# A change to a kernel

A Trainium2 kernel in raw Bass. Each change is traced through the code before it is run; then its result is given, and at the end why.

## The inputs

The reference program's inputs, by name, type and shape:

~~~text
x: float32 [64, 64, 128]
ctx_1024: float32 [64, 64, 128]
mask_SxS2_ik0: int32 [64, 64]
mask_Bx1x1xS2_if1: int32 [64, 1, 1, 64]
L0_xattn_sa_wq: float32 [128, 128]
L0_xattn_sa_bq: float32 [128]
L0_xattn_sa_wk: float32 [128, 128]
L0_xattn_sa_bk: float32 [128]
L0_xattn_sa_wv: float32 [128, 128]
L0_xattn_sa_bv: float32 [128]
L0_xattn_sa_wo: float32 [128, 128]
L0_xattn_sa_bo: float32 [128]
L0_xattn_ca_wq: float32 [128, 128]
L0_xattn_ca_bq: float32 [128]
L0_xattn_ca_wk: float32 [128, 128]
L0_xattn_ca_bk: float32 [128]
L0_xattn_ca_wv: float32 [128, 128]
L0_xattn_ca_bv: float32 [128]
L0_xattn_ca_wo: float32 [128, 128]
L0_xattn_ca_bo: float32 [128]
L0_xattn_ff_w1: float32 [128, 512]
L0_xattn_ff_b1: float32 [512]
L0_xattn_ff_w2: float32 [512, 128]
L0_xattn_ff_b2: float32 [128]
L0_xattn_g1: float32 [128]
L0_xattn_b1: float32 [128]
L0_xattn_g2: float32 [128]
L0_xattn_b2: float32 [128]
L0_xattn_g3: float32 [128]
L0_xattn_b3: float32 [128]
L0_ffn_ln1_g: float32 [128]
L0_ffn_ln1_b: float32 [128]
L0_ffn_ln2_g: float32 [128]
L0_ffn_ln2_b: float32 [128]
L0_ffn_mha_wq: float32 [2, 128, 16, 8]
L0_ffn_mha_bq: float32 [2, 16, 8]
L0_ffn_mha_wk: float32 [2, 128, 16, 8]
L0_ffn_mha_bk: float32 [2, 16, 8]
L0_ffn_mha_wv: float32 [2, 128, 16, 8]
L0_ffn_mha_bv: float32 [2, 16, 8]
L0_ffn_mha_wo: float32 [2, 16, 8, 128]
L0_ffn_mha_bo: float32 [2, 128]
L0_ffn_mha_rw: float32 [128, 2]
L0_ffn_mha_rb: float32 [2]
L0_ffn_ffn_rw: float32 [128, 8]
L0_ffn_ffn_rb: float32 [8]
L0_ffn_fw1: float32 [8, 128, 256]
L0_ffn_fw2: float32 [8, 256, 128]
~~~

## The kernel

This version passes the check below. Parts that the changes do not touch are left out, as marked.

~~~python
from contextlib import ExitStack
import concourse.bass as bass
from concourse import mybir
from concourse.alu_op_type import AluOpType as ALU
ACT = mybir.ActivationFunctionType
AX = mybir.AxisListType
F32 = mybir.dt.float32
BF16 = mybir.dt.bfloat16
I32 = mybir.dt.int32
P = 128
B, S, D = 64, 64, 128
H, DK = 16, 8
GB = 8
NS = 2
NIT = B // GB // NS
T = GB * S
NT = T // P
NPAIR = GB // 2
HALF = H // 2
NJJ = HALF // 2
VW = DK + 1
VB = H * VW
NFF = 512 // P
NE, NC = 8, 256 // P
NA = 4
MASKED = -(2.0 ** 30)
SCALE = float(DK) ** -0.5
ADD, SUB, MUL = ALU.add, ALU.subtract, ALU.mult
CORES = ((0, 0), (1, 0), (0, 1), (1, 1), (0, 2), (0, 3), (1, 2), (1, 3))
NP = NPAIR * len(CORES)
NSLOT = 3
POOL_CST = 8 + NS + 3 + 4 + 2 * 3 + 4 + 4 + 2 + 2
DVE_CST = 22
GAINS = (1, 2, 2, 3, 0, 0, 0)
HEAVY = ("stats", "norm", "v", "mix", "logits", "probs", "mean")
GENERAL = [f"G{i}" for i in range(7 - 2 * NSLOT)]
SLOT_BANKS = {f"X{i}": divmod(i, 2) for i in range(4)}
BANKS = GENERAL + list(SLOT_BANKS)
COPIES = {"turn": 1, "q": 1, "k": 2, "v": 4, "wo": 1, "mix": NT, "h": 1, "fo": 1, "logits": 1, "eh": 1, "eo": NT}
OUTSIDE = (1, 2, 3)
EPS = (1e-5,) * 5 + (1e-6,) * 2
class Signal:
    def __init__(self, sem, per_step, before):
        self.sem, self.per, self.before = sem, per_step, before
    def at(self, it, n):
        return it * self.per + (self.before + n)
def experts(s, of):
    units = [("eh", s, (of[0], c)) for c in range(NC)]
    for e in of:
        if e + 1 in of:
            units += [("eh", s, (e + 1, c)) for c in range(NC)]
        units.append(("eo", s, e))
    return units + [("fin", s, 0)] * (NE - 1 in of)
def schedule():
    order, banks = [], list(GENERAL)
    waiting = {"T": [], "N": []}
    def norm(s, k):
        return [("stats", s, k), None, None, ("norm", s, k)] + [("gain", s, (k, i)) for i in range(GAINS[k])]
    def kv(s, a):
        return [("k", s, a), ("v", s, a)]
    def start(s):
        return norm(s, 0) + [("turn", s, 0), ("q", s, 0), ("turn", s, 1)] + kv(s, 0)
    def after_self(s):
        return [("wo", s, 0)] + norm(s, 1) + [("turn", s, 2), ("q", s, 1)]
    def after_cross(s):
        return ([("wo", s, 1)] + norm(s, 2) + [("turn", s, 3)] + [("h", s, c) for c in range(NFF)] + [("fo", s, 0)]
                + norm(s, 3) + norm(s, 4) + norm(s, 5)
                + [("turn", s, 4), ("mean", s, 0), ("logits", s, 0), ("probs", s, 0)])
    def after_mixed(s):
        return [("mix", s, 1)] + norm(s, 6) + [("turn", s, 5), ("mean", s, 1), ("logits", s, 1), ("probs", s, 1)]
    def place(unit):
        bank = None
        if unit[0] in COPIES:
            bank = banks.pop(0)
            banks.append(bank)
        order.append((*unit, bank))
    def side(todo, heavy=True):
        if todo and todo[0] and todo[0][0] in HEAVY and not heavy:
            return
        unit = todo.pop(0) if todo else None
        if unit:
            place(unit)
            if todo and todo[0] and todo[0][0] == "gain" and unit[0] != "gain":
                place(todo.pop(0))
    def gap(chain, filler):
        assert not any(waiting.values())
        banks[:] = GENERAL + list(SLOT_BANKS)
        chain, filler = [u for u in chain if u], list(filler)
        total, n = len(filler), len(chain)
        while chain or filler:
            side(chain)
            while filler and (total - len(filler)) * n < (n - len(chain)) * total:
                side(filler)
        banks[:] = GENERAL
    def period(new, todo, late):
        t, n = (waiting[u].pop() if waiting[u] else None for u in ("T", "N"))
        if t is not None:
            order.append(("T", None, t, None))
        if n is not None:
            order.append(("N", None, n, None))
        side(todo)
        if new is not None:
            order.append(("S", 0, new, None))
        side(todo)
        if n is not None:
            order.append(("O", None, n, None))
        todo[:0] = late
        if t is not None:
            order.append(("H", None, t, None))
        if new is not None:
            order.append(("S", 1, new, None))
            waiting["T"].append(new)
        side(todo, heavy=False)
        if t is not None:
            order.append(("W", None, t, None))
            waiting["N"].append(t)
        side(todo, heavy=False)
    def core(k, early, late=()):
        todo = list(early)
        for i in range(NPAIR):
            period(NPAIR * k + i, todo, list(late) if i == 1 else [])
        return todo
    def flush(todo):
        while any(waiting.values()):
            period(None, todo, [])
    def rest(todo):
        for unit in todo:
            if unit:
                place(unit)
    first, last = experts(1, range(NE // 2)), experts(1, range(NE // 2, NE))
    gap(start(0), first)
    rest(core(0, start(1)))
    rest(core(1, kv(0, 1), after_self(0)))
    rest(core(2, kv(1, 1), after_self(1)))
    a = core(3, [], after_cross(0))
    flush(a)
    gap(a + [("q", 0, 2)] + kv(0, 2), last)
    place(("fetch", 0, 0))
    b = core(4, [("q", 0, 3)] + kv(0, 3), after_cross(1))
    rest(core(5, b + [("q", 1, 2)] + kv(1, 2), [("mix", 0, 0)]))
    a = core(6, [("q", 1, 3)] + kv(1, 3), after_mixed(0))
    a = core(7, a, [("mix", 1, 0)])
    flush(a)
    gap(a + after_mixed(1), experts(0, range(NE)))
    return order
class Banks:
    def __init__(self, order):
        self.of, self.filled, self.copied = {}, dict.fromkeys(BANKS, 0), dict.fromkeys(BANKS, 0)
        self.after = []
        for unit, s, arg, bank in order:
            if bank:
                self.of[unit, s, arg] = (bank, self.filled[bank], self.copied[bank])
                self.filled[bank] += 1
                self.copied[bank] += COPIES[unit]
            self.after.append(dict(self.copied))
        self.experts = [(s, arg) for unit, s, arg, _ in order if unit == "eo"]
def build(nc, x, ctx_in, mask_sa, mask_ca, w, out):
# ... lines 158 to 162 left out
    with ExitStack() as stack:
        def sb(name, shape, dt=F32):
            return stack.enter_context(nc.sbuf_tensor(name, shape, dt))
        def sbs(name, shape, dt=F32, n=NS):
            return [sb(f"{name}_{i}", shape, dt) for i in range(n)]
        def sem(name, per_step):
            s = Signal(stack.enter_context(nc.semaphore(name)), per_step, int(per_step > 0))
            if per_step:
                primed.append(s.sem)
            return s
        def sems(name, per_step):
            return [sem(f"{name}_{i}", per_step) for i in range(NS)]
# ... lines 175 to 180 left out
        spread = sb("spread", [64, 2, P], BF16)
# ... lines 182 to 184 left out
        wq = sb("wq", [P, NA, D])
        wk = sb("wk", [P, NA, D])
        wv = sb("wv", [P, NA, D])
        wo = sb("wo", [P, NA, D])
        bq = sb("bq", [P, NA])
        bk = sb("bk", [P, 2, NA])
        b_in = sb("b_in", [P, 2, NA])
        half_of = sb("half_of", [P, 2])
        by_8 = sb("by_8", [P, H])
        bv = sb("bv", [P, NA, D])
        bo = sb("bo", [P, NA, D])
        gcol = sb("gcol", [P, 4])
        bcol = sb("bcol", [P, 4])
        grow = sb("grow", [P, 3, D])
        brow = sb("brow", [P, 3, D])
        w1 = sb("w1", [P, NFF, P])
        b1 = sb("b1", [P, NFF])
        w2 = sb("w2", [P, NFF, D])
        b2 = sb("b2", [P, D])
# ... lines 204 to 233 left out
        qt = sbs("qt", [P, T])
        qd = sbs("qd", [P, HALF, T])
# ... lines 236 to 245 left out
        psS = [stack.enter_context(nc.psum_tensor(f"psS{i}", [P, 1024], F32)) for i in range(NSLOT)]
        psG = {b: stack.enter_context(nc.psum_tensor(f"ps{b}", [P, 512], F32)) for b in GENERAL}
        psT = stack.enter_context(nc.psum_tensor("psT", [P, 512], F32))
# ... lines 249 to 252 left out
        pool_cst, dve_cst, act_cst, pe_cst = sem("pool_cst", 0), sem("dve_cst", 0), sem("act_cst", 0), sem("pe_cst", 0)
# ... lines 254 to 257 left out
        stats, meanvar, hat = sems("stats", 7 * NT), sems("meanvar", 7 * NT), sems("hat", 7 * NT)
        pw = sems("pw", 4 * 2 + 3 * 3)
        PW = (0, 2, 5, 8, 11, 13, 15, 17)
        residual = sems("residual", 5)
        x1_steps, acc_init = sems("x1_steps", 3), sems("acc_init", 2 * NT)
        nsummed, nbcast = sems("nsummed", 2), sems("nbcast", 2)
        rt, rt_exp = sems("rt", 5 + 5 + 9), sems("rt_exp", 2)
        fin_ready = sems("fin_ready", 1)
        QD = 16 * HALF
        qd_in = sems("qd_in", QD * len(CORES) // 2)
        scored, turned, maxed = sem("scored", 2 * NP), sem("turned", 2 * NP), sem("maxed", NP)
        max_t, max_q, max_d = sem("max_t", NP), sem("max_q", 2 * NP), sem("max_d", NP)
        shifted, exped, pved = sem("shifted", NP), sem("exped", NP), sem("pved", NP)
        inverted, normed = sem("inverted", NP), sem("normed", 2 * NP)
        o_ps, o_sb = sem("o_ps", NP), sem("o_sb", 2 * NP)
        core_of = {c: k for k, c in enumerate(CORES)}
        def full(it, key):
            bank, f, _ = uses.of[key]
            return filled[bank].sem, filled[bank].at(it, f + 1)
        def out_of(it, key, n=None):
            bank, _, c = uses.of[key]
            return copied[bank].sem, copied[bank].at(it, c + (COPIES[key[0]] if n is None else n))
        def latest(keys, but=()):
            by_bank = {uses.of[key][0]: key for key in keys}
            return [key for b, key in by_bank.items() if b not in but]
        def done(it, signal, n):
            return signal.sem, signal.at(it, max(n, 0))
        def spread_in(it, k):
            return done(it, qd_in[k % 2], QD * (k // 2 + 1))
        block = stack.enter_context(nc.Block())
        tiles = "(t p) d -> p t d"
        def rep(ap, n):
            return ap.rearrange("(a n) -> a n", a=1).broadcast_to([P, n])
        def col(ap):
            return ap.rearrange("(p a) -> p a", a=1)
# ... lines 293 to 322 left out
        N_CST = 16 * len(loads)
# ... lines 324 to 328 left out
        def _(sp):
            nonlocal uses
            uses = step_uses
            def fetch(s, group):
                rows = bass.ts(group, T)
                sp.dma_start(xt[s][:, :, :], x_rows[rows, :].rearrange(tiles, p=P)).then_inc(x_in[s].sem, 16)
                sp.dma_start(ct[s][:, :, :], ctx_rows[rows, :].rearrange(tiles, p=P)).then_inc(ctx_ready[s].sem, 16)
            def fetch_mask(s, group):
                sp.dma_start(pm_int[:, :], pm_rows[:, bass.ts(group, T)].broadcast_to([P, T])).then_inc(pm_in[s].sem, 16)
            for s in primed:
                sp.sem_inc(s, 1)
            sp.dma_start(m_int[:, :], mask_sa).then_inc(mask_in.sem, 16)
            fetch(0, 0)
            fetch_mask(0, 0)
            for dst, src in loads:
                sp.dma_start(dst, src).then_inc(cst_in.sem, 16)
            def q(it, s, a):
                k = core_of[s, a]
                sp.wait_ge(*out_of(it, ("q", s, a)))
                sp.nop(nofuse=True)
                sp.wait_ge(*done(it, scored, 2 * NPAIR * (k - 1)))
                for j in range(HALF):
                    r = slice(2 * DK * j, 2 * DK * (j + 1))
                    sp.dma_start(qd[k % 2][r, j, :], qt[k % 2][r, :])\
                        .then_inc(qd_in[k % 2].sem, 16)
            def fin_(it, s, _):
                rows = bass.ts(NIT + it - 1 if s else it, T)
                sp.wait_ge(*done(it, fin_ready[s], 1))
                sp.nop(nofuse=True)
                sp.dma_start(out_rows[rows, :].rearrange(tiles, p=P), acc[s][:, :, :]).then_inc(stored[s].sem, 16)
            with sp.Fori(0, NIT) as it:
                sp.wait_ge(*done(it, x1_steps[1], 0))
                sp.nop(nofuse=True)
                fetch(1, NIT + it)
                sp.wait_ge(*done(it, pm_ready[0], 4))
                sp.nop(nofuse=True)
                fetch_mask(1, NIT + it)
                for unit, s, arg, _ in order:
                    if unit == "q":
                        q(it, s, arg)
                    if unit == "fin":
                        fin_(it, s, arg)
                    if unit == "fetch":
                        sp.wait_ge(*done(it, x1_steps[0], 3))
                        sp.nop(nofuse=True)
                        fetch(0, it + 1)
                        fetch_mask(0, it + 1)
            uses = end_uses
            for unit, s, arg, _ in end:
                if unit == "fin":
                    fin_(NIT, s, arg)
            for s in range(NS):
                sp.wait_ge(*done(NIT, stored[s], 16 * s))
        NO_GROUP = [ft[1][5], acc[1], x1[1], wsel[1]]
        @block.gpsimd
        def _(pool):
# ... lines 385 to 388 left out
            for t, value in fills:
                pool.memset(t[tuple(slice(None) for _ in t.shape)], value).then_inc(pool_cst.sem, 1)
            n = len(fills)
            pool.wait_ge(pool_cst.sem, n)
# ... lines 393 to 399 left out
            pool.affine_select(out=earlier[:, :, :], in_=earlier[:, :, :], compare_op=ALU.is_gt, fill=0.0, base=0,
                               pattern=[[1, NE], [-1, NE]], channel_multiplier=0).then_inc(pool_cst.sem, 1)
            pool.affine_select(out=spread[:, :, :].rearrange("p b (g k) -> p b g k", g=2),
                               in_=spread[:, :, :].rearrange("p b (g k) -> p b g k", g=2),
# ... lines 404 to 415 left out
                               compare_op=ALU.is_ge, fill=0.0, base=15,
                               pattern=[[16, 2], [32, 2], [0, S]], channel_multiplier=-1).then_inc(pool_cst.sem, 1)
            pool.affine_select(out=by_8[:, :], in_=by_8[:, :], compare_op=ALU.is_ge, fill=0.0, base=DK - 1,
                               pattern=[[DK, H]], channel_multiplier=-1).then_inc(pool_cst.sem, 1)
            pool.wait_ge(pool_cst.sem, n + 2)
            pool.wait_ge(cst_in.sem, N_CST)
            pool.tensor_tensor(out=bo[:, 1, :], in0=bo[:, 1, :], in1=brow[:, 0, :], op=ADD).then_inc(pool_cst.sem, 1)
            pool.tensor_tensor(out=b2[:, :], in0=b2[:, :], in1=brow[:, 1, :], op=ADD).then_inc(pool_cst.sem, 1)
            pool.wait_ge(pool_cst.sem, POOL_CST)
            def stats_(it, s, k):
                if k in OUTSIDE:
                    pool.wait_ge(*done(it, meanvar[s], NT * (k + 1)))
                    pool.tensor_tensor(out=rs[s][:, 1, :], in0=mv[s][:, :, 1], in1=half_pow[:, :], op=ALU.pow)\
                        .then_inc(pw[s].sem, 1)
                else:
                    pool.wait_ge(*done(it, pw[s], PW[k] + 1))
                    pool.tensor_tensor(out=rs[s][:, 0, :], in0=rs[s][:, 1, :], in1=mhalf_pow[:, :], op=ALU.pow)\
                        .then_inc(pw[s].sem, 1)
            def gain(it, s, step):
                k, i = step
                with_bias = (bo[:, 0, :], bo[:, 1, :], b2[:, :], brow[:, 2, :])[k]
                row = with_bias if i or not k else grow[:, k - 1, :]
                dst, signal, n = (x1[s], x1_steps[s], i) if k == 3 else (resid[s], residual[s], (0, 1, 3)[k] + i)
                if i == 0:
                    pool.wait_ge(*done(it, hat[s], NT * (k + 1)))
                else:
                    pool.wait_ge(*done(it, signal, n))
                pool.tensor_tensor(
                    out=dst[:, :, :], in0=dst[:, :, :] if i else hats[s][k][:, :, :],
                    in1=xt[s][:, :, :] if i == 2 else row.unsqueeze(1).broadcast_to([P, NT, D]),
                    op=MUL if k and i == 0 else ADD).then_inc(signal.sem, 1)
            def T_(it, _, n):
                pool.wait_ge(*done(it, max_q, 2 * n + 2))
                pool.wait_ge(*done(it, shifted, n - 1))
                pool.tensor_tensor(
                    out=dd[:, n % 2, :].rearrange("p (c q) -> p c q", q=32),
                    in0=heads_eq[:, :].unsqueeze(2).broadcast_to([64, 16, 32]),
                    in1=m2[:, n % 2, :].unsqueeze(1).broadcast_to([64, 16, 32]), op=MUL).then_inc(max_d.sem, 1)
            def fin_(it, s, _):
                pool.wait_ge(*out_of(it, ("eo", s, NE - 1)))
                pool.tensor_tensor(out=acc[s][:, :, :], in0=acc[s][:, :, :], in1=x1[s][:, :, :], op=ADD)\
                    .then_inc(fin_ready[s].sem, 1)
            mine = {"stats": stats_, "gain": gain, "T": T_, "fin": fin_}
            with pool.Fori(0, NIT) as it:
                for unit, s, arg, _ in order:
                    if unit in mine:
                        mine[unit](it, s, arg)
            uses = end_uses
            for unit, s, arg, _ in end:
                if unit in mine:
                    mine[unit](NIT, s, arg)
        @block.scalar
        def _(act):
# ... lines 469 to 472 left out
            act.activation(q_any[:, :].rearrange("p (b q) -> p b q", q=S),
                           psT[:, 0:S].unsqueeze(1).broadcast_to([P, GB, S]), ACT.Copy).then_inc(act_cst.sem, 1)
            act.wait_ge(pe_cst.sem, 4)
            act.activation(wo[:, :, :].rearrange("p a n -> p (a n)"), psG[:, :], ACT.Copy).then_inc(act_cst.sem, 1)
            act.wait_ge(dve_cst.sem, DVE_CST)
            def bank(key):
                b = uses.of[key][0]
                return bank_of[b], copied[b].sem
            def turn(it, s, i):
                src, sem_ = bank(("turn", s, i))
                act.wait_ge(*full(it, ("turn", s, i)))
                if i < 2:
                    act.activation(ft[s][i][:, :], src, ACT.Copy).then_inc(sem_, 1)
                else:
                    act.activation(ft[s][i][:, :], src, ACT.Identity, bias=bcol[:, i - 2:i - 1],
                                   scale=gcol[:, i - 2:i - 1]).then_inc(sem_, 1)
            def q(it, s, a):
                if a == 0:
                    return
                k = core_of[s, a]
                src, sem_ = bank(("q", s, a))
                act.wait_ge(*full(it, ("q", s, a)))
                act.wait_ge(*spread_in(it, k - 2))
                act.activation(qt[k % 2][:, :], src, ACT.Identity, bias=bq[:, a:a + 1]).then_inc(sem_, 1)
            def k_(it, s, a):
                if a == 1:
                    return
                k = core_of[s, a]
                src, sem_ = bank(("k", s, a))
                act.wait_ge(*full(it, ("k", s, a)))
                act.wait_ge(*done(it, scored, 2 * NPAIR * (k - 1)))
                for gg in range(2):
                    act.activation(kst[k % 2][:, :, gg, :], src.rearrange("p (b k) -> p b k", k=S), ACT.Identity,
                                   bias=bk[:, gg, a:a + 1], scale=half_of[:, gg:gg + 1]).then_inc(sem_, 1)
            def H_(it, _, n):
                act.wait_ge(*done(it, shifted, n + 1))
                act.wait_ge(*done(it, pved, n - 1))
                act.activation(pr[:, n % 2, :, :].rearrange("p b c -> p (b c)"), psS[n % NSLOT][:, :], ACT.Exp,
                               scale=SCALE).then_inc(exped.sem, 1)
            def O_(it, _, n):
                k, i = divmod(n, NPAIR)
                act.wait_ge(*done(it, o_ps, n + 1))
                if k >= 2:
                    s, a = CORES[k - 2]
                    act.wait_ge(*full(it, ("mix", s, a - 2) if a > 1 else ("wo", s, a)))
                for jj in range(2):
                    act.activation(o2[k % 2][64 * jj:64 * jj + 64, 2 * i:2 * i + 2, :],
                                   psT[0:64, 0:256].rearrange("p (b j q) -> p b j q", b=2, j=2)[:, :, jj, :],
                                   ACT.Copy).then_inc(o_sb.sem, 1)
            def h(it, s, c):
                src, sem_ = bank(("h", s, c))
                act.wait_ge(*full(it, ("h", s, c)))
                for key in latest([("fo", 0, 0)] if s else [], (uses.of["h", s, c][0],)):
                    act.wait_ge(*full(it, key))
                act.activation(ht[:, c, :], src, ACT.Relu, bias=b1[:, c:c + 1]).then_inc(sem_, 1)
            def mean(it, s, k):
                act.wait_ge(*done(it, nsummed[s], k + 1))
                act.activation(nbc[s][:, :, :], nsum[s][:, :].unsqueeze(2).broadcast_to([P, GB, S]), ACT.Copy,
                               scale=1.0 / S).then_inc(nbcast[s].sem, 1)
            def logits(it, s, k):
                ne = (2, NE)[k]
                act.wait_ge(*done(it, rt[s], 5 * k + 2))
                act.activation(ex_l[s][:, :, 0:ne], lg[s][:, :, 0:ne], ACT.Exp).then_inc(rt_exp[s].sem, 1)
# ... lines 536 to 558 left out
        def _(dve):
            nonlocal uses
            uses = step_uses
            dve.memset(ones_row[:, :], 1.0).then_inc(dve_cst.sem, 1)
            dve.wait_ge(pool_cst.sem, POOL_CST)
            for gg in range(2):
                dve.tensor_copy(eye_bf[:, gg, :], ident[0:S, 0:S]).then_inc(dve_cst.sem, 1)
            dve.tensor_copy(perm_q.rearrange("p (j g d) -> p g j d", g=2, d=DK),
                            ident[:, :].rearrange("p (g j d) -> p g j d", g=2, d=DK)).then_inc(dve_cst.sem, 1)
            for gg in range(2):
                dve.tensor_copy(
                    perm_o.rearrange("p (j t g d) -> p g t j d", j=2, t=NJJ, d=DK)[:, gg],
                    ident[:, :].rearrange("p (g t j d) -> p g t j d", g=2, t=NJJ, d=DK)[:, gg])\
                    .then_inc(dve_cst.sem, 1)
            dve.tensor_reduce(half_of[:, :], by_8[:, :].rearrange("p (j g) -> p g j", g=2), axis=AX.X, op=ADD)\
                .then_inc(dve_cst.sem, 1)
            dve.wait_ge(mask_in.sem, 16)
            dve.tensor_scalar(m_open[:, :], m_int[:, :], 0.0, None, ALU.not_equal).then_inc(dve_cst.sem, 1)
            dve.wait_ge(dve_cst.sem, 8)
            dve.tensor_reduce(q_open[:, :], m_open[:, :], axis=AX.X, op=ALU.max).then_inc(dve_cst.sem, 1)
            dve.wait_ge(dve_cst.sem, 9)
            dve.tensor_scalar(q_diag[:, :], ident[0:S, 0:S], q_open[:, 0:1], None, MUL).then_inc(dve_cst.sem, 1)
            dve.wait_ge(cst_in.sem, N_CST)
            for i, dst in enumerate((wq, wk)):
                for a in range(NA):
                    dve.tensor_copy(dst[:, a, :].rearrange("p (j g d) -> p g j d", g=2, d=DK),
                                    raw[:, i, a, :].rearrange("p (g j d) -> p g j d", g=2, d=DK))\
                        .then_inc(dve_cst.sem, 1)
            dve.wait_ge(pe_cst.sem, 1)
            dve.tensor_scalar(mask_t[:, :], psG[0:S, 0:S], 1.0, -MASKED, SUB, MUL).then_inc(dve_cst.sem, 1)
            dve.wait_ge(pe_cst.sem, 3)
            dve.tensor_copy(bq[:, :], psT[:, 0:NA]).then_inc(dve_cst.sem, 1)
            for gg in range(2):
                dve.tensor_scalar(bk[:, gg, :], psT[:, NA:2 * NA], half_of[:, gg:gg + 1], None, MUL)\
                    .then_inc(dve_cst.sem, 1)
            dve.wait_ge(act_cst.sem, 2)
            dve.wait_ge(dve_cst.sem, DVE_CST)
            def bank(key):
                b = uses.of[key][0]
                return bank_of[b], copied[b].sem
            def source(s, k):
                return (xt[s], res[s], res[s], res[s], x1[s], hats[s][4], acc[s])[k]
            def stats_(it, s, k):
                if k == 0:
                    dve.wait_ge(*done(it, x_in[s], 16))
                elif k < 3:
                    dve.wait_ge(*out_of(it, ("wo", s, k - 1)))
                elif k == 3:
                    dve.wait_ge(*out_of(it, ("fo", s, 0)))
                elif k == 4:
                    dve.wait_ge(*done(it, x1_steps[s], 3))
                elif k == 5:
                    dve.wait_ge(*done(it, hat[s], 5 * NT))
                else:
                    dve.wait_ge(*out_of(it, ("mix", s, 1)))
                for t in range(NT):
                    dve.bn_stats(st[s][:, t, :], source(s, k)[:, t, :]).then_inc(stats[s].sem, 1)
                dve.wait_ge(*done(it, stats[s], NT * (k + 1)))
                dve.nop(nofuse=True)
                for t in range(NT):
                    dve.bn_aggr(mv[s][:, t, :], st[s][:, t, :]).then_inc(meanvar[s].sem, 1)
                if k not in OUTSIDE:
                    dve.wait_ge(*done(it, meanvar[s], NT * (k + 1)))
                    dve.tensor_scalar(rs[s][:, 1, :], mv[s][:, :, 1], EPS[k], None, ADD).then_inc(pw[s].sem, 1)
            def norm_(it, s, k):
                if k in OUTSIDE:
                    dve.wait_ge(*done(it, pw[s], PW[k] + 1))
                    dve.tensor_scalar(rs[s][:, 1, :], rs[s][:, 1, :], EPS[k], None, ADD).then_inc(pw[s].sem, 1)
                    dve.wait_ge(*done(it, pw[s], PW[k] + 2))
                    dve.reciprocal(rs[s][:, 0, :], rs[s][:, 1, :]).then_inc(pw[s].sem, 1)
# ... lines 629 to 632 left out
                if k == 0:
# ... lines 634 to 637 left out
                    for gg in range(2):
                        dve.tensor_scalar(pm_bias[s][:, :, gg, :], pm_int[0:1, :].rearrange("p (b k) -> p b k", k=S),
                                          0.0, MASKED, ALU.is_equal, MUL).then_inc(pm_ready[s].sem, 1)
            def q(it, s, a):
                if a:
                    return
                k = core_of[s, 0]
                src, sem_ = bank(("q", s, 0))
                dve.wait_ge(*full(it, ("q", s, 0)))
                dve.wait_ge(*spread_in(it, k - 2))
                dve.scalar_tensor_tensor(out=qt[k % 2][:, :], in0=src, scalar=bq[:, 0:1], in1=q_any[:, :], op0=ADD,
                                         op1=MUL).then_inc(sem_, 1)
            def k_(it, s, a):
                if a != 1:
                    return
                k = core_of[s, 1]
                src, sem_ = bank(("k", s, 1))
                dve.wait_ge(*full(it, ("k", s, 1)))
                dve.wait_ge(*done(it, scored, 2 * NPAIR * (k - 1)))
                for gg in range(2):
                    dve.scalar_tensor_tensor(
                        out=kst[k % 2][:, :, gg, :], in0=src.rearrange("p (b k) -> p b k", k=S),
                        scalar=bk[:, gg, 1:2], in1=pm[s][:, gg, :].rearrange("p (b k) -> p b k", k=S), op0=ADD,
                        op1=MUL).then_inc(sem_, 1)
            def v(it, s, a):
                k = core_of[s, a]
                src_, sem_ = bank(("v", s, a))
                dve.wait_ge(*full(it, ("v", s, a)))
                dve.wait_ge(*done(it, pved, NPAIR * (k - 2)))
                for c in range(2):
                    for gg in range(2):
# ... lines 669 to 671 left out
                        dve.tensor_tensor(out=vb[k % 3][64 * gg:64 * gg + 64, c:GB:2, gg, :, 0:DK],
                                          in0=src[:, :, gg, :, :],
                                          in1=bias.unsqueeze(1).broadcast_to([64, NT, HALF, DK]), op=ADD)\
                            .then_inc(sem_, 1)
            def S_(it, c, n):
                dve.wait_ge(*done(it, scored, 2 * n + c + 1))
                if c == 0:
                    dve.wait_ge(*done(it, maxed, n))
                dve.transpose(tr[:, 512 * c:512 * c + 512], psS[n % NSLOT][:, 512 * c:512 * c + 512])\
                    .then_inc(turned.sem, 1)
                if c == 1:
                    dve.wait_ge(*done(it, turned, 2 * n + 2))
                    dve.wait_ge(*done(it, max_t, n - 1))
                    dve.tensor_reduce(rmax[:, n % 2, :], tr[:, :].rearrange("p (c k) -> p c k", k=32), axis=AX.X,
                                      op=ALU.max).then_inc(maxed.sem, 1)
            def T_(it, _, n):
                dve.wait_ge(*done(it, max_t, n + 1))
                dve.wait_ge(*done(it, max_d, n - 1))
                for gg in range(2):
                    src = psT[0:32, 256 + 64 * gg:320 + 64 * gg].rearrange("p (k q) -> p q k", k=2)
                    dve.tensor_reduce(m2[32 * gg:32 * gg + 32, n % 2, :], src, axis=AX.X, op=ALU.max)\
                        .then_inc(max_q.sem, 1)
            def N_(it, _, n):
                o = psS[n % NSLOT][:, 0:2 * VB].rearrange("p (c j v) -> p c j v", j=2, v=VW)
                dve.wait_ge(*done(it, pved, n + 1))
                dve.reciprocal(rd[:, n % 2, :], o[:, :, :, DK]).then_inc(inverted.sem, 1)
                dve.wait_ge(*done(it, inverted, n + 1))
                dve.wait_ge(*done(it, o_ps, n - 1))
                for jj in range(2):
                    r = slice(64 * jj, 64 * jj + 64)
                    dve.tensor_tensor(
                        out=on[r, n % 2, :, :].rearrange("p b (c d) -> p (b c) d", d=DK), in0=o[r, :, jj, 0:DK],
                        in1=rd[r, n % 2, :].rearrange("p (c j) -> p c j", j=2)[:, :, jj].unsqueeze(2)
                        .broadcast_to([64, 16, DK]), op=MUL).then_inc(normed.sem, 1)
            def wo_(it, s, a):
                src, sem_ = bank(("wo", s, a))
                dve.wait_ge(*full(it, ("wo", s, a)))
                dve.wait_ge(*done(it, residual[s], 2 * a + 1))
                dve.tensor_tensor(out=res[s][:, :, :], in0=src.rearrange("p (t d) -> p t d", d=D),
                                  in1=resid[s][:, :, :], op=ADD).then_inc(sem_, 1)
            def fo(it, s, _):
                src, sem_ = bank(("fo", s, 0))
                dve.wait_ge(*full(it, ("fo", s, 0)))
                dve.wait_ge(*done(it, residual[s], 5))
                dve.tensor_tensor(out=res[s][:, :, :], in0=src.rearrange("p (t d) -> p t d", d=D),
                                  in1=resid[s][:, :, :], op=ADD).then_inc(sem_, 1)
            def mix(it, s, m):
                src, sem_ = bank(("mix", s, m))
                dve.wait_ge(*full(it, ("mix", s, m)))
                if m:
                    dve.wait_ge(*out_of(it, ("mix", s, 0)))
                else:
                    dve.wait_ge(*done(it, acc_init[s], 2 * NT))
                for t in range(NT):
                    dve.scalar_tensor_tensor(out=acc[s][:, t, :], in0=src[:, P * t:P * t + P],
                                             scalar=p1[s][:, t, m:m + 1], in1=acc[s][:, t, :], op0=MUL, op1=ADD)\
                        .then_inc(sem_, 1)
            def mean(it, s, k):
                dve.wait_ge(*out_of(it, ("turn", s, 4 + k)))
                dve.tensor_reduce(nsum[s][:, :], ft[s][4 + k][:, :].rearrange("p (b s) -> p b s", s=S), axis=AX.X,
                                  op=ADD).then_inc(nsummed[s].sem, 1)
            def logits(it, s, k):
                ne, rb, n = (2, NE)[k], (rb1, rb2)[k], 5 * k
# ... lines 735 to 744 left out
            def probs(it, s, k):
# ... lines 746 to 778 left out
                dve.wait_ge(*done(it, rt[s], n + 4))
                dve.tensor_reduce(l, beats[:, :, :, :], axis=AX.X, op=ADD).then_inc(rt[s].sem, 1)
                dve.wait_ge(*done(it, rt[s], n + 5))
                dve.scalar_tensor_tensor(out=ws, in0=l, scalar=2.0, in1=p, op0=ALU.is_lt, op1=MUL)\
                    .then_inc(rt[s].sem, 1)
                dve.wait_ge(*done(it, rt[s], n + 6))
                dve.tensor_reduce(m, ws, axis=AX.X, op=ADD).then_inc(rt[s].sem, 1)
                dve.wait_ge(*done(it, rt[s], n + 7))
                dve.reciprocal(m, m).then_inc(rt[s].sem, 1)
# ... lines 788 to 791 left out
            def eo(it, s, e):
                src, sem_ = bank(("eo", s, e))
                dve.wait_ge(*full(it, ("eo", s, e)))
                if e:
                    dve.wait_ge(*out_of(it, ("eo", s, e - 1)))
                for t in range(NT):
                    dve.scalar_tensor_tensor(out=acc[s][:, t, :], in0=src[:, P * t:P * t + P],
                                             scalar=wsel[s][:, t, e:e + 1], in1=acc[s][:, t, :], op0=MUL, op1=ADD)\
                        .then_inc(sem_, 1)
            mine = {"stats": stats_, "norm": norm_, "q": q, "k": k_, "v": v, "S": S_, "T": T_, "N": N_, "wo": wo_,
                    "fo": fo, "mix": mix, "mean": mean, "logits": logits, "probs": probs, "eo": eo}
            with dve.Fori(0, NIT) as it:
                for unit, s, arg, _ in order:
                    if unit in mine:
                        mine[unit](it, s, arg)
            uses = end_uses
            for unit, s, arg, _ in end:
                if unit in mine:
                    mine[unit](NIT, s, arg)
        @block.tensor
        def _(pe):
            nonlocal uses
            uses = step_uses
            pe.wait_ge(dve_cst.sem, 10)
            pe.wait_ge(pool_cst.sem, POOL_CST)
            pe.transpose(psG[0:S, 0:S], m_open[:, :], ident[0:S, 0:S]).then_inc(pe_cst.sem, 1)
            pe.matmul(psT[:, 0:S], ones[0:S, :], q_diag[:, :], start=True, stop=True).then_inc(pe_cst.sem, 1)
            pe.wait_ge(cst_in.sem, N_CST)
            pe.wait_ge(act_cst.sem, 1)
            pe.matmul(psT[:, 0:2 * NA], perm_q, b_in[:, :, :].rearrange("p i a -> p (i a)"), start=True, stop=True)\
                .then_inc(pe_cst.sem, 1)
            pe.wait_ge(dve_cst.sem, 19)
            pe.matmul(psG[:, :], perm_o, raw[:, 2, :, :].rearrange("p a n -> p (a n)"), start=True, stop=True)\
                .then_inc(pe_cst.sem, 1)
            pe.wait_ge(act_cst.sem, 2)
            pe.wait_ge(dve_cst.sem, DVE_CST)
            pairs = [0]
            def bank(it, key, *inputs):
                b, _, c = uses.of[key]
                pe.wait_ge(*done(it, copied[b], c))
                for other in latest(inputs, (b,)):
                    pe.wait_ge(*out_of(it, other))
                if b in SLOT_BANKS:
                    pe.wait_ge(*done(it, normed, 2 * pairs[0]))
                return bank_of[b], filled[b].sem
            def turn(it, s, i):
                src = (hats[s][0], ct[s], hats[s][1], hats[s][2], hats[s][5], hats[s][6])[i]
                dst, sem_ = bank(it, ("turn", s, i))
                if i == 1:
                    pe.wait_ge(*done(it, ctx_ready[s], 16))
                else:
                    pe.wait_ge(*done(it, hat[s], NT * (1, 0, 2, 3, 6, 7)[i]))
                for t in range(NT):
                    last = pe.transpose(dst[:, P * t:P * t + P], src[:, t, :], ident[:, :])
                last.then_inc(sem_, 1)
            def q(it, s, a):
                i = (0, 2, 4, 4)[a]
                dst, sem_ = bank(it, ("q", s, a), ("turn", s, i))
                pe.matmul(dst, wq[:, a, :], ft[s][i][:, :], start=True, stop=True).then_inc(sem_, 1)
            def k_(it, s, a):
                i = (0, 1, 4, 4)[a]
                dst, sem_ = bank(it, ("k", s, a), ("turn", s, i))
                pe.matmul(dst, wk[:, a, :], ft[s][i][:, :], start=True, stop=True).then_inc(sem_, 1)
            def v(it, s, a):
                i = (0, 1, 4, 4)[a]
                dst, sem_ = bank(it, ("v", s, a), ("turn", s, i))
                for t in range(NT):
                    last = pe.matmul(dst[:, P * t:P * t + P], ft[s][i][:, P * t:P * t + P], wv[:, a, :],
                                     start=True, stop=True)
                last.then_inc(sem_, 1)
            def S_(it, c, n, at):
                k, i = divmod(n, NPAIR)
                s, a = CORES[k]
                pairs[0] = n + 1
                if c == 0:
                    shared = [b for b, (slot, _) in SLOT_BANKS.items() if slot == n % NSLOT]
                    if i == 0:
                        pe.wait_ge(*spread_in(it, k))
                        for key in latest([("k", s, a)], shared):
                            pe.wait_ge(*out_of(it, key))
                        if a == 1:
                            pe.wait_ge(*done(it, pm_ready[s], 4))
                    for b in shared:
                        pe.wait_ge(*done(it, copied[b], at.get(b, 0)))
                    pe.wait_ge(*done(it, normed, 2 * (n - NSLOT + 1)))
                b = 2 * i + c
                dst = psS[n % NSLOT][:, 512 * c:512 * c + 512]
# ... lines 879 to 883 left out
                if a == 1:
                    last = pe.matmul(dst, pm_bias[s][:, b, :, :].rearrange("p g k -> p (g k)"), ones_row[:, :],
                                     start=False, stop=True)
                last.then_inc(scored.sem, 1)
            def T_(it, _, n, outputs):
                pe.wait_ge(*done(it, maxed, n + 1))
                pe.wait_ge(*done(it, o_sb, 2 * outputs))
                pe.wait_ge(*done(it, max_q, 2 * n))
                pe.transpose(psT[0:32, 256:384], rmax[:, n % 2, :], ident[:, :]).then_inc(max_t.sem, 1)
            def H_(it, _, n):
                pe.wait_ge(*done(it, max_d, n + 1))
                for c in range(2):
                    last = pe.matmul(psS[n % NSLOT][:, 512 * c:512 * c + 512], spread[:, c, :], dd[:, n % 2, :],
                                     start=False, stop=True, skip_group_check=True)
                last.then_inc(shifted.sem, 1)
            def W_(it, _, n):
                k, i = divmod(n, NPAIR)
                s, a = CORES[k]
                if i == 0:
                    pe.wait_ge(*out_of(it, ("v", s, a)))
                pe.wait_ge(*done(it, exped, n + 1))
                for c in range(2):
                    for t in range(NJJ):
                        last = pe.matmul(psS[n % NSLOT][:, VB * c + 36 * t:VB * c + 36 * t + 36],
                                         pr[:, n % 2, c, P * t:P * t + P],
                                         vb[k % 3][:, 2 * i + c, :, 2 * t:2 * t + 2, :]
                                         .rearrange("p g j v -> p g (j v)"), start=True, stop=True)
                last.then_inc(pved.sem, 1)
            def O_(it, _, n, maxima):
                pe.wait_ge(*done(it, normed, 2 * n + 2))
                pe.wait_ge(*done(it, max_q, 2 * maxima))
                pe.wait_ge(*done(it, o_sb, 2 * n))
                pe.nop(nofuse=True)
                for c in range(2):
                    last = pe.transpose(psT[0:64, P * c:P * c + P], on[:, n % 2, c, :], ident[:, :])
                last.then_inc(o_ps.sem, 1)
            def project(it, key, a):
                s = key[1]
                k = core_of[s, a]
                dst, sem_ = bank(it, key)
                pe.wait_ge(*done(it, o_sb, 2 * NPAIR * (k + 1)))
                for t in range(NT):
                    last = pe.matmul(dst[:, P * t:P * t + P], o2[k % 2][:, 2 * t:2 * t + 2, :]
                                     .rearrange("p b q -> p (b q)"), wo[:, a, :], start=True, stop=True)
                last.then_inc(sem_, 1)
            def wo_(it, s, a):
                project(it, ("wo", s, a), a)
            def mix(it, s, m):
                project(it, ("mix", s, m), 2 + m)
            def h(it, s, c):
                dst, sem_ = bank(it, ("h", s, c), ("turn", s, 3))
                pe.matmul(dst, w1[:, c, :], ft[s][3][:, :], start=True, stop=True).then_inc(sem_, 1)
            def fo(it, s, _):
                dst, sem_ = bank(it, ("fo", s, 0), *(("h", s, c) for c in range(NFF)))
                for t in range(NT):
                    for c in range(NFF):
                        last = pe.matmul(dst[:, P * t:P * t + P], ht[:, c, P * t:P * t + P], w2[:, c, :],
                                         start=c == 0, stop=c == NFF - 1)
                last.then_inc(sem_, 1)
            def logits(it, s, k):
                ne, rw = (2, NE)[k], (rw1, rw2)[k]
                dst, sem_ = bank(it, ("logits", s, k))
                pe.wait_ge(*done(it, nbcast[s], k + 1))
                for t in range(NT):
                    last = pe.matmul(dst[:, ne * t:ne * t + ne], nbc[s][:, 2 * t:2 * t + 2, :]
                                     .rearrange("p b s -> p (b s)"), rw[:, :], start=True, stop=True)
                last.then_inc(sem_, 1)
            def eh(it, s, ec):
                e, c = ec
                key = ("eh", s, ec)
                dst, sem_ = bank(it, key) if s else bank(it, key, ("turn", s, 5))
                b = step_uses.of["turn", s, 5][0]
                if s and b != uses.of[key][0]:
                    pe.wait_ge(*done(it, copied[b], 0))
                pe.matmul(dst, e1[:, e, c, :], ft[s][5][:, :], start=True, stop=True).then_inc(sem_, 1)
            def eo(it, s, e):
                dst, sem_ = bank(it, ("eo", s, e), *(("eh", s, (e, c)) for c in range(NC)))
                for t in range(NT):
                    for c in range(NC):
                        last = pe.matmul(dst[:, P * t:P * t + P], eht[:, e % 2, c, P * t:P * t + P], e2[:, e, c, :],
                                         start=c == 0, stop=c == NC - 1)
                last.then_inc(sem_, 1)
# ... lines 966 to 984 left out
def kernel(**inputs):
# ... lines 986 to 990 left out
    for name, value in inputs.items():
        a = np.ascontiguousarray(value)
        arrays[f"in_{name}"] = a
        ap[name] = nc.dram_tensor(f"in_{name}", a.shape, mybir.dt.from_np(a.dtype), kind="ExternalInput").ap()
    out = nc.dram_tensor("out_0", (B, S, D), F32, kind="ExternalOutput").ap()
# ... lines 996 to 1012 left out
~~~

## The check

Each version is built for the chip and then run in the instruction-level simulator with its race detector on. The run must end, and the outputs must be finite and agree with the reference within bounds. A version can fail by a data race, a semaphore race, a deadlock, NaN or inf, wrong values, a read of memory that it has not written, or a refusal by the build. The simulator fills memory that was never written with NaN and refuses most reads of bytes that still belong to an earlier tile.

## Change 1, to the kernel above

~~~diff
--- before.py
+++ after.py
@@ -1,4 +1,5 @@
 from contextlib import ExitStack
+from itertools import zip_longest
 import concourse.bass as bass
 from concourse import mybir
 from concourse.alu_op_type import AluOpType as ALU
@@ -30,7 +31,7 @@
 NP = NPAIR * len(CORES)
 NSLOT = 3
 POOL_CST = 8 + NS + 3 + 4 + 2 * 3 + 4 + 4 + 2 + 2
-DVE_CST = 22
+DVE_CST = 23
 GAINS = (1, 2, 2, 3, 0, 0, 0)
 HEAVY = ("stats", "norm", "v", "mix", "logits", "probs", "mean")
 GENERAL = [f"G{i}" for i in range(7 - 2 * NSLOT)]
@@ -39,6 +40,7 @@
 COPIES = {"turn": 1, "q": 1, "k": 2, "v": 4, "wo": 1, "mix": NT, "h": 1, "fo": 1, "logits": 1, "eh": 1, "eo": NT}
 OUTSIDE = (1, 2, 3)
 EPS = (1e-5,) * 5 + (1e-6,) * 2
+NFLUSH = 5
 class Signal:
     def __init__(self, sem, per_step, before):
         self.sem, self.per, self.before = sem, per_step, before
@@ -61,9 +63,9 @@
     def start(s):
         return norm(s, 0) + [("turn", s, 0), ("q", s, 0), ("turn", s, 1)] + kv(s, 0)
     def after_self(s):
-        return [("wo", s, 0)] + norm(s, 1) + [("turn", s, 2), ("q", s, 1)]
+        return [("wo", s, 0)] + norm(s, 1) + [("turn", s, 2), ("q", s, 1), ("spread", s, 1)]
     def after_cross(s):
-        return ([("wo", s, 1)] + norm(s, 2) + [("turn", s, 3)] + [("h", s, c) for c in range(NFF)] + [("fo", s, 0)]
+        return ([("wo", s, 1)] + norm(s, 2) + [("turn", s, 3)] + [("h", s, c) for c in range(NFF)] + [None, ("fo", s, 0)]
                 + norm(s, 3) + norm(s, 4) + norm(s, 5)
                 + [("turn", s, 4), ("mean", s, 0), ("logits", s, 0), ("probs", s, 0)])
     def after_mixed(s):
@@ -120,28 +122,35 @@
         for i in range(NPAIR):
             period(NPAIR * k + i, todo, list(late) if i == 1 else [])
         return todo
-    def flush(todo):
+    def flush(todo, late=()):
         while any(waiting.values()):
-            period(None, todo, [])
+            period(None, todo, late)
+            late = ()
     def rest(todo):
         for unit in todo:
             if unit:
                 place(unit)
+    def together(*lists):
+        return [u for step in zip_longest(*lists) for u in step if u]
     first, last = experts(1, range(NE // 2)), experts(1, range(NE // 2, NE))
     gap(start(0), first)
     rest(core(0, start(1)))
     rest(core(1, kv(0, 1), after_self(0)))
     rest(core(2, kv(1, 1), after_self(1)))
     a = core(3, [], after_cross(0))
-    flush(a)
-    gap(a + [("q", 0, 2)] + kv(0, 2), last)
+    flush(a, last[:NFLUSH])
+    b = after_cross(1)
+    ahead = b.index(("norm", 1, 3))
+    gap(a + [("q", 0, 2)] + kv(0, 2), together(last[NFLUSH:], b[:ahead]))
     place(("fetch", 0, 0))
-    b = core(4, [("q", 0, 3)] + kv(0, 3), after_cross(1))
+    b = core(4, b[ahead:] + [("q", 0, 3)] + kv(0, 3))
     rest(core(5, b + [("q", 1, 2)] + kv(1, 2), [("mix", 0, 0)]))
     a = core(6, [("q", 1, 3)] + kv(1, 3), after_mixed(0))
     a = core(7, a, [("mix", 1, 0)])
-    flush(a)
-    gap(a + after_mixed(1), experts(0, range(NE)))
+    rest(a)
+    e = experts(0, range(NE))
+    flush([], e[:NFLUSH])
+    gap(after_mixed(1), e[NFLUSH:])
     return order
 class Banks:
     def __init__(self, order):
@@ -191,6 +200,7 @@
         b_in = sb("b_in", [P, 2, NA])
         half_of = sb("half_of", [P, 2])
         by_8 = sb("by_8", [P, H])
+        col_of = sb("col_of", [P, HALF])
         bv = sb("bv", [P, NA, D])
         bo = sb("bo", [P, NA, D])
         gcol = sb("gcol", [P, 4])
@@ -264,6 +274,7 @@
         rt, rt_exp = sems("rt", 5 + 5 + 9), sems("rt_exp", 2)
         fin_ready = sems("fin_ready", 1)
         QD = 16 * HALF
+        qd_first, qd_second = sem("qd_first", 2), sem("qd_second", 2)
         qd_in = sems("qd_in", QD * len(CORES) // 2)
         scored, turned, maxed = sem("scored", 2 * NP), sem("turned", 2 * NP), sem("maxed", NP)
         max_t, max_q, max_d = sem("max_t", NP), sem("max_q", 2 * NP), sem("max_d", NP)
@@ -349,7 +360,8 @@
                 sp.wait_ge(*done(it, scored, 2 * NPAIR * (k - 1)))
                 for j in range(HALF):
                     r = slice(2 * DK * j, 2 * DK * (j + 1))
-                    sp.dma_start(qd[k % 2][r, j, :], qt[k % 2][r, :])\
+                    c = slice(2 * P if a == 1 else 0, T)
+                    sp.dma_start(qd[k % 2][r, j, c], qt[k % 2][r, c])\
                         .then_inc(qd_in[k % 2].sem, 16)
             def fin_(it, s, _):
                 rows = bass.ts(NIT + it - 1 if s else it, T)
@@ -422,6 +434,7 @@
             pool.tensor_tensor(out=bo[:, 1, :], in0=bo[:, 1, :], in1=brow[:, 0, :], op=ADD).then_inc(pool_cst.sem, 1)
             pool.tensor_tensor(out=b2[:, :], in0=b2[:, :], in1=brow[:, 1, :], op=ADD).then_inc(pool_cst.sem, 1)
             pool.wait_ge(pool_cst.sem, POOL_CST)
+            pool.wait_ge(dve_cst.sem, 9)
             def stats_(it, s, k):
                 if k in OUTSIDE:
                     pool.wait_ge(*done(it, meanvar[s], NT * (k + 1)))
@@ -444,6 +457,13 @@
                     out=dst[:, :, :], in0=dst[:, :, :] if i else hats[s][k][:, :, :],
                     in1=xt[s][:, :, :] if i == 2 else row.unsqueeze(1).broadcast_to([P, NT, D]),
                     op=MUL if k and i == 0 else ADD).then_inc(signal.sem, 1)
+            def spread_(it, s, a):
+                k, c = core_of[s, a], slice(P, 2 * P)
+                pool.wait_ge(*out_of(it, ("q", s, a)))
+                pool.wait_ge(*done(it, scored, 2 * NPAIR * (k - 1)))
+                pool.tensor_tensor(out=qd[k % 2][:, :, c], in0=qt[k % 2][:, c].unsqueeze(1).broadcast_to([P, HALF, P]),
+                                 in1=col_of[:, :].unsqueeze(2).broadcast_to([P, HALF, P]), op=MUL)\
+                    .then_inc(qd_second.sem, 1)
             def T_(it, _, n):
                 pool.wait_ge(*done(it, max_q, 2 * n + 2))
                 pool.wait_ge(*done(it, shifted, n - 1))
@@ -455,7 +475,7 @@
                 pool.wait_ge(*out_of(it, ("eo", s, NE - 1)))
                 pool.tensor_tensor(out=acc[s][:, :, :], in0=acc[s][:, :, :], in1=x1[s][:, :, :], op=ADD)\
                     .then_inc(fin_ready[s].sem, 1)
-            mine = {"stats": stats_, "gain": gain, "T": T_, "fin": fin_}
+            mine = {"stats": stats_, "gain": gain, "spread": spread_, "T": T_, "fin": fin_}
             with pool.Fori(0, NIT) as it:
                 for unit, s, arg, _ in order:
                     if unit in mine:
@@ -572,11 +592,13 @@
                     .then_inc(dve_cst.sem, 1)
             dve.tensor_reduce(half_of[:, :], by_8[:, :].rearrange("p (j g) -> p g j", g=2), axis=AX.X, op=ADD)\
                 .then_inc(dve_cst.sem, 1)
+            dve.tensor_reduce(col_of[:, :], by_8[:, :].rearrange("p (j g) -> p j g", g=2), axis=AX.X, op=ADD)\
+                .then_inc(dve_cst.sem, 1)
             dve.wait_ge(mask_in.sem, 16)
             dve.tensor_scalar(m_open[:, :], m_int[:, :], 0.0, None, ALU.not_equal).then_inc(dve_cst.sem, 1)
-            dve.wait_ge(dve_cst.sem, 8)
+            dve.wait_ge(dve_cst.sem, 9)
             dve.tensor_reduce(q_open[:, :], m_open[:, :], axis=AX.X, op=ALU.max).then_inc(dve_cst.sem, 1)
-            dve.wait_ge(dve_cst.sem, 9)
+            dve.wait_ge(dve_cst.sem, 10)
             dve.tensor_scalar(q_diag[:, :], ident[0:S, 0:S], q_open[:, 0:1], None, MUL).then_inc(dve_cst.sem, 1)
             dve.wait_ge(cst_in.sem, N_CST)
             for i, dst in enumerate((wq, wk)):
@@ -684,6 +706,13 @@
                     dve.wait_ge(*done(it, max_t, n - 1))
                     dve.tensor_reduce(rmax[:, n % 2, :], tr[:, :].rearrange("p (c k) -> p c k", k=32), axis=AX.X,
                                       op=ALU.max).then_inc(maxed.sem, 1)
+            def spread_(it, s, a):
+                k, c = core_of[s, a], slice(0, P)
+                dve.wait_ge(*out_of(it, ("q", s, a)))
+                dve.wait_ge(*done(it, scored, 2 * NPAIR * (k - 1)))
+                dve.tensor_tensor(out=qd[k % 2][:, :, c], in0=qt[k % 2][:, c].unsqueeze(1).broadcast_to([P, HALF, P]),
+                                 in1=col_of[:, :].unsqueeze(2).broadcast_to([P, HALF, P]), op=MUL)\
+                    .then_inc(qd_first.sem, 1)
             def T_(it, _, n):
                 dve.wait_ge(*done(it, max_t, n + 1))
                 dve.wait_ge(*done(it, max_d, n - 1))
@@ -798,7 +827,7 @@
                     dve.scalar_tensor_tensor(out=acc[s][:, t, :], in0=src[:, P * t:P * t + P],
                                              scalar=wsel[s][:, t, e:e + 1], in1=acc[s][:, t, :], op0=MUL, op1=ADD)\
                         .then_inc(sem_, 1)
-            mine = {"stats": stats_, "norm": norm_, "q": q, "k": k_, "v": v, "S": S_, "T": T_, "N": N_, "wo": wo_,
+            mine = {"stats": stats_, "norm": norm_, "spread": spread_, "q": q, "k": k_, "v": v, "S": S_, "T": T_, "N": N_, "wo": wo_,
                     "fo": fo, "mix": mix, "mean": mean, "logits": logits, "probs": probs, "eo": eo}
             with dve.Fori(0, NIT) as it:
                 for unit, s, arg, _ in order:
@@ -812,7 +841,7 @@
         def _(pe):
             nonlocal uses
             uses = step_uses
-            pe.wait_ge(dve_cst.sem, 10)
+            pe.wait_ge(dve_cst.sem, 11)
             pe.wait_ge(pool_cst.sem, POOL_CST)
             pe.transpose(psG[0:S, 0:S], m_open[:, :], ident[0:S, 0:S]).then_inc(pe_cst.sem, 1)
             pe.matmul(psT[:, 0:S], ones[0:S, :], q_diag[:, :], start=True, stop=True).then_inc(pe_cst.sem, 1)
@@ -820,7 +849,7 @@
             pe.wait_ge(act_cst.sem, 1)
             pe.matmul(psT[:, 0:2 * NA], perm_q, b_in[:, :, :].rearrange("p i a -> p (i a)"), start=True, stop=True)\
                 .then_inc(pe_cst.sem, 1)
-            pe.wait_ge(dve_cst.sem, 19)
+            pe.wait_ge(dve_cst.sem, 20)
             pe.matmul(psG[:, :], perm_o, raw[:, 2, :, :].rearrange("p a n -> p (a n)"), start=True, stop=True)\
                 .then_inc(pe_cst.sem, 1)
             pe.wait_ge(act_cst.sem, 2)
@@ -865,8 +894,12 @@
                 pairs[0] = n + 1
                 if c == 0:
                     shared = [b for b, (slot, _) in SLOT_BANKS.items() if slot == n % NSLOT]
+                    if i < 2 and a == 1:
+                        signal, before = (qd_first, qd_second)[i], [x for _, x in CORES[:k]].count(1)
+                        pe.wait_ge(*done(it, signal, before + 1))
+                    elif i == (2 if a == 1 else 0):
+                        pe.wait_ge(*spread_in(it, k))
                     if i == 0:
-                        pe.wait_ge(*spread_in(it, k))
                         for key in latest([("k", s, a)], shared):
                             pe.wait_ge(*out_of(it, key))
                         if a == 1:
~~~

### Trace

1. Hunks in diff order.
 - Import of `zip_longest`.
 - `DVE_CST` goes from 22 to 23.
 - `NFLUSH = 5`.
 - `after_self` gains a unit `("spread", s, 1)`.
 - `after_cross` gains a `None` before `fo`.
 - `flush` takes `late`, and `together` interleaves lists.
 - The schedule's tail is rewritten: experts of s=1 go into the flush, the front of `after_cross(1)` into the second gap as filler, and its rest into core 4 ahead of `("q", 0, 3)`.
 - Buffer `col_of` [P, 8].
 - Semaphores `qd_first` and `qd_second`, 2 per step.
 - SP's DMAs for a==1 cover columns 256:512 only.
 - Pool waits `dve_cst` for 9. Pool `spread_` writes qd columns 128:256.
 - DVE writes `col_of`, its constant waits move by one, and its `spread_` writes columns 0:128.
 - PE's constant waits become 11 and 20.
 - PE's `S_` waits on the new signals when a==1.

2. Constant counts. DVE increments run: ones_row 1, eye_bf 3, perm_q 4, perm_o 6, half_of 7, col_of 8, m_open 9, q_open 10, q_diag 11, wq/wk 19, mask_t 20, bq 21, bk 23. The wait for 9 precedes the read of m_open, 10 the read of q_open, 11 (PE) covers q_diag, 20 (PE) covers mask_t's read of psG, and 23 equals `DVE_CST`. Pool's wait for 9 covers col_of. DVE needs only `POOL_CST` and `mask_in` to get there, and Pool's wait comes after its own `POOL_CST` wait, so no cycle forms.

3. Is col_of the right mask? by_8[p, h] is 1 where p//8 == h. Summing over g in "(j g) -> p j g" gives 1 where p//16 == j. The DMA form wrote rows 16j to 16j+15 of `qd[.., j, :]`, which is the same diagonal, and the products elsewhere are 0, the value those places need. The operands are F32 SBUF tensors starting at partition 0, which suits VectorE and GpSimd. Values agree.

4. Signals of the spread. `at(it, n)` is 2*it + 1 + n, and the two spread units per step (s=0 and s=1) give 2 increments. Core 2 waits for before+1 = 1 and core 3 for 2. Pair i reads columns 128i to 128i+127: i=0 is DVE's part, i=1 Pool's, and i=2 and 3 the DMA's, behind `elif i == (2 if a == 1 else 0)`. The DMA count stays at 8 per core. All three parts match their waits.

5. Reuse of qt and qd. Could Act's q(0,2) overwrite qt[0] while Pool still reads it? `spread_in(it, k - 2)` covers the DMA only. However, `act.wait_ge(*full(it, ("q", s, a)))` follows a PE matmul issued after core 2's `S_` had waited on both qd_first and qd_second. So the reads are over. Overwriting qd waits `scored` for 2*NPAIR*(k-1), which covers core k-2. Closed.

6. Position of spread(0,1). In core 1 the todo `k, v` is placed in period 0; period 1 places wo; period 2 stats and the Nones; period 3 norm with a gain, gain, turn 2, q(0,1). Spread is left over and `rest(core(1, ...))` places it before core 2. Core 2 has the same shape for spread(1,1). Both precede their consumers.

7. The first flush. Core 3 places wo in period 1; stats and two Nones in period 2; norm2 with a gain, gain, turn 3, h0 in period 3. Flush period 1 places h1 and h2, then the late list gives eh4 (c=0, c=1). Flush period 2 places eh5 twice, eo4, h3. What remains begins `None, fo(0,0)`. The gap drops the None and its first `side(chain)` places fo(0,0), so h(1, c) in the filler comes later. Act's wait for fo(0,0) before it rewrites `ht` therefore points backwards, and PE meets no cycle there.

8. fin(1) against gain(1,3), both touching x1[1]. The filler order is ... eo7, gain, fin, turn3, h0..h3, fo, stats3. Pool's pow of stats(1,3) follows fin, DVE's norm(1,3) waits `PW[3] + 1`, and the gain waits `hat`. That chain orders fin's read ahead of the rewrite. The body of `norm_` is partly left out, so the waits there stay unjudged.

9. Core 4. Its early list is `b[ahead:] + [("q", 0, 3)] + kv(0, 3)`: norm3, gain, gain, gain, stats4, None, None, norm4, stats5, None, None, norm5, turn4, mean, logits, probs, q03, k03, v03. A period has four `side` calls, the last two with heavy=False.
 - Period 0: norm3 with one gain; gain; gain; stats4 refused as heavy.
 - Period 1: stats4; None; None; norm4 refused.
 - Period 2: norm4; stats5; None; None.
 - Period 3: norm5; turn4; mean refused twice.
 
 Left over: mean, logits, probs, q03, k03, v03. Even with no refusal, 16 sides could only just reach q03, so the shortfall does not hang on a detail of the simulation.

10. Does anything place those leftovers before core 5? For core 1, `rest` did. Here the line is `b = core(4, ...)`, followed by `rest(core(5, b + [("q", 1, 2)] + kv(1, 2), [("mix", 0, 0)]))`. The leftovers become core 5's todo. Core 5's first period runs: T(19), N(18), `side` places mean(1,0), then `order.append(("S", 0, new, None))` with new = 20. So S(0,20) stands before q(0,3) in `order`. Before the change q03 headed core 4's todo, and period 0 placed it.

11. What does S(0,20) wait for? k = 5, i = 0, CORES[5] = (0, 3), so a = 3. `i < 2 and a == 1` is false and `elif i == (2 if a == 1 else 0)` is true. PE runs `pe.wait_ge(*spread_in(it, 5))`, which needs qd_in[1] to reach 128 * 3 = 384 above this step's base. Cores 1 and 3 have given 256. The other 128 come from SP's `q(it, 0, 3)`, which waits `out_of(it, ("q", 0, 3))`. That is Act's copy, which waits for the `full` signal that PE's matmul q(0,3) raises.

12. Could PE reach q(0,3) past the wait? Each engine has its own single instruction stream, and the only PE reordering the Trainium skill's TensorE page gives is the pull-ahead of LDWEIGHTS; matmuls keep program order. The matmul of q(0,3) lies behind a wait that only it can release. The `k(0,3)` wait after it has the same flaw. PE's dispatch loop is left out, but S and q both come from `order`, as in the printed loops of the other engines.

13. The final flush: `e[:NFLUSH]` has five units, two placed in its first period and three in its second, so none is lost. after_mixed(0) is used up by core 7's period 1, so turn(0,5) and probs(0,1) precede them. No extra fault there.

14. Weighing. The spread arithmetic, its signals and the flush reorderings hold on the printed lines. The scheduling of q(0,3) after S(0,20) is met in the first trip and on every timing: PE waits for a DMA that depends on PE's own later matmul. The forecast is a deadlock.

Verdict before the run: it deadlocks (chance of passing: 4 in 100).

### Result

The version deadlocked.

~~~text
DeadlockException: Deadlock detected!
simulate(): machine quiescent with 6 timeline(s) still parked — deadlock:
  Core 0: DVE waits for PE, PE waits for SP, SP waits for ACT, ACT waits for DVE.
  The program has branches, so an instruction said to be still to come may never run.
  Core 0: DVE is stuck at I-2578 (EventSemaphore, just before kernel.py:702): scored (Sem154) is 41 and must be >= 42. PE I-3417 (Matmult, kernel.py:915) adds 1 on each pass of its loop, and PE is stuck in that loop at I-4414; 63 more instructions would add to it.
  Core 0: PE is stuck at I-4414 (RegisterAlu, just before kernel.py:912): qd_in_1 (Sem153) is 257 and must be >= 385. SP I-228 (DMACopy, kernel.py:364) adds 16 on each pass of its loop, and SP is stuck in that loop at I-314; 31 more instructions would add to it.
  Core 0: SP is stuck at I-314 (EventSemaphore, just before kernel.py:364): copied_G0 (Sem111) is 54 and must be >= 56. ACT I-803 (Activation, kernel.py:568) adds 1 on each pass of its loop, and ACT is stuck in that loop at I-1192; 115 more instructions would add to it.
  Core 0: ACT is stuck at I-1192 (Activation, kernel.py:555): rt_1 (Sem145) is 1 and must be >= 3. DVE I-2587 (TensorReduce, kernel.py:770) would add 1, but comes 5 instructions after I-2578, where DVE is stuck; 18 more instructions would add to it.
  Core 0: PL is stuck at I-689 (RegisterAlu, just before kernel.py:470): max_q (Sem158) is 41 and must be >= 43. DVE I-1675 (TensorReduce, kernel.py:721) adds 1 on each pass of its loop, and DVE is stuck in that loop at I-2578; 63 more instructions would add to it.
~~~

## Trying a fix

Steps 9 to 11 found it: PE is stuck with qd_in_1 at 257, needing 385 = 1 + 128 * 3, before S(0,20). SP waits for copied_G0, 54 against 56. A repair must place ("q", 0, 3) and kv(0, 3) inside core 4; heading its list restores their old place.

~~~diff
--- before.py
+++ after.py
@@ -144,5 +144,5 @@
     gap(a + [("q", 0, 2)] + kv(0, 2), together(last[NFLUSH:], b[:ahead]))
     place(("fetch", 0, 0))
-    b = core(4, b[ahead:] + [("q", 0, 3)] + kv(0, 3))
+    b = core(4, [("q", 0, 3)] + kv(0, 3) + b[ahead:])
     rest(core(5, b + [("q", 1, 2)] + kv(1, 2), [("mix", 0, 0)]))
     a = core(6, [("q", 1, 3)] + kv(1, 3), after_mixed(0))
~~~

Period 0 of core 4 places q(0,3) and k(0,3), and period 1 places v(0,3), all before S(0,20). The leftover norm(1,5), turn, mean, logits and probs enter core 5, where period 2 still reaches q(1,2) and k(1,2), and period 3 v(1,2). Order is unchanged up to core 4. What remains is a fault past the old stall, in the new final flush, the second trip or the left-out lines; that risk looks modest. Chance of passing: 85 in 100.

The patched version passed the check.

The run confirms that moving q(0,3) and kv(0,3) to the head of core 4's list cures the deadlock, and that no second fault shows in the check; the patched version was not run on a chip. It keeps every part of the change, and gives up only some lead: the rest of `after_cross(1)` starts in period 1 rather than 0. The units need not stand inside core 4, as the text before the run said: q(0,3) and k(0,3) must precede S(0,20), and v(0,3) must precede W(20). Placing core 4's leftovers with `rest(...)` and dropping `b` from core 5's list would also put them there; that was not run.

## Why change 1 failed

The deciding rule comes from the code and the message: neither the producer that a wait needs nor anything that this producer depends on may stand behind that wait on the waiting engine. Here PE's wait for qd_in_1 before S(0,20) needs SP's DMAs of q(0,3), and these need PE's own matmul of q(0,3), which comes later in `order`. The Trainium skill allows PE to pull only LDWEIGHTS ahead, so a chip would hang too (not run). What protected these lines before the change was the place of q(0,3) at the head of core 4's list, since `rest` is not applied to core 4's leftovers.

The trace in hindsight. The forecast was right. Steps 9 to 11 decided it: with four sides refused, q(0,3) is left over and S(0,20) precedes it in `order`. The last sentence of step 9 is false: without the four refusals the sixteenth side would place q(0,3) and core 5's first side k(0,3), both before S(0,20), so the shortfall does hang on the refusals. Step 11 followed q(0,3) to PE's own matmul; the message's cycle runs through Act at the logits Exp and DVE at S(0,20), a further link of the same misordering. Step 4 leaned on the left-out matmul lines of `S_` for the columns that a pair reads, step 8 on the partly hidden `norm_`, and step 12 on PE's hidden dispatch loop; the message bears out the latter's order. The spread arithmetic and both flushes, judged in steps 3 to 7 and 13, stand unchanged in the patched version, which passed.

To carry over. When a change reorders work fed into a fixed number of filler places, count the places and check that each producer is placed before the unit that waits for it, leftovers included.
